# A change to a kernel

A Trainium2 kernel in raw Bass. Each change is traced through the code before it is run; then its result is given, and at the end why.

## The inputs

The reference program's inputs, by name, type and shape:

~~~text
x: float32 [10000, 768]
src: int32 [12500]
dst: int32 [12500]
L0_gnn_norm_g: float32 [768]
L0_gnn_norm_b: float32 [768]
L0_gnn_W1: float32 [768, 768]
L0_gnn_a_src1: float32 [4, 192]
L0_gnn_a_dst1: float32 [4, 192]
L0_gnn_b1: float32 [768]
L0_gnn_W2: float32 [768, 192]
L0_gnn_a_src2: float32 [2, 96]
L0_gnn_a_dst2: float32 [2, 96]
L0_gnn_b2: float32 [192]
L0_gnn_Wu: float32 [960, 768]
L0_gnn_bu: float32 [768]
L1_gnn_W_fc: float32 [64, 64]
L1_gnn_attn_l: float32 [12, 64]
L1_gnn_attn_r: float32 [12, 64]
L1_gnn_W_res: float32 [64, 64]
L2_gnn_W: float32 [768, 768]
L2_gnn_b: float32 [768]
L3_gnn_W1: float32 [768, 768]
L3_gnn_b1: float32 [768]
L3_gnn_W2: float32 [768, 768]
L3_gnn_b2: float32 [768]
~~~

## The kernel

This version passes the check below. Parts that the changes do not touch are left out, as marked.

~~~python
import concourse.bass as bass
from concourse import mybir
from concourse.alu_op_type import AluOpType as ALU
from contextlib import ExitStack
F32 = mybir.dt.float32
F32R = mybir.dt.float32r
BF16 = mybir.dt.bfloat16
I32 = mybir.dt.int32
ACT = mybir.ActivationFunctionType
AX = mybir.AxisListType
P = 128
N = 10000
E = 12500
D = 768
NT = (N + P - 1) // P
LAST_ROWS = N - (NT - 1) * P
GROUP = 4
NC = -(-E // (P * GROUP)) * GROUP
# ... lines 19 to 24 left out
EPS = 1e-5
SLOPE = 0.2
KC = D // P
# ... lines 28 to 30 left out
UNROLL = 4
# ... lines 32 to 34 left out
HB, HX, HC = 198, 196, 10
C1 = 4 * HB
# ... lines 37 to 40 left out
AT_A, AT_B = 98, 138
assert EP * EC == E and NT % UNROLL == 3
class Count:
# ... lines 44 to 49 left out
    def link(self, eng, ins):
        self.n += 1
        ins.then_inc(self.sem, 1)
        eng.wait_ge(self.sem, self.base + self.n)
# ... lines 54 to 92 left out
def tile_rows(ap, t):
    if isinstance(t, int):
        return ap[t * P:t * P + rows_of(t), :]
# ... lines 96 to 101 stand in the diff
    sc1 = dram("sc1", (N, 10))
    h2 = dram("h2", (N, HX))
    out2 = dram("out2", (N, 192))
    u = dram("u", (N, CU))
    x1 = dram("x1", (N, D + 25))
    sc3 = dram("sc3", (N, 25))
    packed2 = dram("packed2", ((NC + 2) * P, 2))
    sources = dram("sources", (NT * P, 1))
    x2 = dram("x2", (2 * N, D))
    x3 = dram("x3", (2 * N, D))
    with ExitStack() as ctx:
        def sb(name, shape, dt=F32):
            return ctx.enter_context(nc.sbuf_tensor(name, shape, dt))
        g = {
            "iota": sb("iota", [P, P]), "ident": sb("ident", [P, P]), "upper": sb("upper", [P, P]),
            "ones": sb("ones", [P, P]), "last_lane": sb("last_lane", [P, 1]), "eps": sb("eps", [P, 1]),
            "own": sb("own", [P, NT]), "dinv": sb("dinv", [P, NT]), "own1": sb("own1", [P, NT]),
            "has_own": sb("has_own", [P, NT]), "has_in": sb("has_in", [P, NT]),
# ... lines 120 to 123 left out
            "one_i": sb("one_i", [P, NT], I32), "sq": sb("sq", [P, NT]), "deg": sb("deg", [P, NT]), "deg_eps": sb("deg_eps", [P, NT]),
            "src2_i": sb("src2_i", [P, NC], I32), "put2_i": sb("put2_i", [P, NC], I32),
            "seg_end2": sb("seg_end2", [P, NC]), "carry_end2": sb("carry_end2", [P, NC]),
            "same_f": sb("same_f", [NC, H_MAX * P]), "same_b": sb("same_b", [NC, H_MAX * P]),
            "cont_f": sb("cont_f", [NC, P]), "cont_b": sb("cont_b", [NC, P]),
# ... lines 129 to 135 stand in the diff
                return mid.enter_context(nc.sbuf_tensor(name, shape, dt))
            g["rows_x"] = mid_sb("rows_x", [P, SC, D + 25])
            g["alpha"], g["own_w"] = mid_sb("alpha", [P, NC, H_MAX]), mid_sb("own_w", [P, NC, H_MAX])
            update_pass(nc, g, a, u, out2, x1, sc3)
            third_layer(nc, g, x1, sc3, agg)
        g["rows"] = sb("rows", [P, S2, D])
        heads_pass(nc, g, a, x1, agg, x2[0:N, :])
# ... lines 143 to 145 left out
        conv_layer(nc, g, "cv", x2, x3[0:N, :], a["L2_gnn_W"], a["L2_gnn_b"], res=x2)
        conv_layer(nc, g, "c3a", x3, x2[0:N, :], a["L3_gnn_W1"], a["L3_gnn_b1"])
        conv_layer(nc, g, "c3b", x2, out, a["L3_gnn_W2"], a["L3_gnn_b2"], res=x3, last=True)
# ... lines 149 to 151 left out
    def to(self, t):
        while self.t < t:
            self.step(self.t)
            self.t += 1
def rest_groups(eng, g, body):
    total = eng.value_load(g["total_i"][0:1, 0:1], min_val=0, max_val=E)
    with eng.If(total > SG * GROUP * P):
        with eng.Fori(0, (NG - SG) // 2) as k:
# ... lines 160 to 166 stand in the diff
        def overlay(name, *makers):
            made, most, base = [], 0, nc.sbuf_base
# ... lines 169 to 175 left out
        T = 2 * NT
        ins = sb("ins", [P, UNROLL, D])
        xn = sb("xn", [P, 2, D])
# ... lines 179 to 186 stand in the diff
        own_e = sb("own_e", [P, NC])
        own_r = sb("own_r", [NC, P])
        pen_rf, pen_rb = sb("pen_rf", [4, NC]), sb("pen_rb", [4, NC])
        cpen_f, cpen_b = sb("cpen_f", [NC, P]), sb("cpen_b", [NC, P])
        (w1_hi, w1_lo), (ring, kept_rows, stage) = overlay(
            "a",
            lambda s: (s("w1_hi", [P, KC, C1], F32R), s("w1_lo", [P, KC, C1], F32R)),
            lambda s: (lambda r: (r[:, 0:GROUP * 2 * C1].rearrange("p (c k f) -> p c k f", c=GROUP, k=2),
                                  r[:, 0:SC * 2 * HX].rearrange("p (c k f) -> p c k f", c=SC, k=2),
                                  s("stage", [P, GROUP, 2, HX])))(s("rows", [P, SC * 2 * HX])))
        (w1, w_st), hots_, (wu_hi, wu_lo) = overlay(
# ... lines 198 to 225 left out
        def prep_tiles(s):
            return {n: s(n, shape, dt) for n, shape, dt in (
                ("hi_f", [EP, EC], F32), ("lo_f", [EP, EC], F32), ("rec", [EP, EC, 2], F32),
                ("diff", [EP, EC], F32), ("same", [EP, EC], F32), ("rank", [EP, EC], F32),
                ("rank_i", [EP, EC], I32), ("ix4", [EP, GROUP], I32), ("rec4", [EP, GROUP, 2], F32),
# ... lines 231 to 237 stand in the diff
        pt.update(prep_tiles(sb))
        pt.update(early)
        pt.update(hots_)
        b_col, g_col, b1_col, c_col = sb("b_col", [P, KC]), sb("g_col", [P, KC]), sb("b1_col", [96, 8]), sb("c_col", [96, 8])
        c_row = const[0:1, 0:D]
        b2_col, w_fc, att_t = sb("b2_col", [P, 2]), sb("w_fc", [64, 64]), sb("att_t", [64, 2, 12])
        turned_ps = ctx.enter_context(nc.psum_tensor("fr_turned_ps", [P, 8, P], F32))
        prods = [ctx.enter_context(nc.psum_tensor(f"fr_prod{i}", [P, 2, 512], F32)) for i in range(2)]
        pa = ctx.enter_context(nc.psum_tensor("fr_pa", [P, 512], F32))
        pb = ctx.enter_context(nc.psum_tensor("fr_pb", [P, 512], F32))
        HALF1 = C1 // 2
        pieces = [(0, 0, HALF1), (1, HALF1, C1)]
        loaded = [sem(f"loaded{j}") for j in range(UNROLL)]
        stored = [sem(f"stored{j}") for j in range(UNROLL)]
        built, turned, hi_done, split_done = sem("built"), sem("turned"), sem("hi_done"), sem("split_done")
        multiplied, prod_read, out_ready = sem("multiplied"), sem("prod_read"), sem("out_ready")
        spread, rooted, shifted = sem("spread"), sem("rooted"), sem("shifted")
        dve_self = sem("dve_self")
        w1_in, w2_in, small_in, wu_in = [sem(f"w1_in{s}") for s in range(KC)], sem("w2_in"), sem("small_in"), sem("wu_in")
# ... lines 257 to 259 left out
        const_ps, const_read, w1_rounded, w1_ready = sem("const_ps"), sem("const_read"), sem("w1_rounded"), sem("w1_ready")
        up_zero, v_made, v_read, wu_made, wu_rounded, wu_ready = (sem("up_zero"), sem("v_made"), sem("v_read"), sem("wu_made"),
                                                                  sem("wu_rounded"), sem("wu_ready"))
# ... lines 263 to 265 left out
        packs, slots, hots, hist, deg_done, deg_root, node_done, sc_stored = (
            sem("packs"), sem("slots"), sem("hots"), sem("hist"), sem("deg_done"), sem("deg_root"), sem("node_done"), sem("sc_stored"))
        zeros, reloaded, rows_done, rows_up, lists_done = (sem("zeros"), sem("reloaded"), sem("rows_done"), sem("rows_up"),
                                                           sem("lists_done"))
        lists_up, own_done = sem("lists_up"), sem("own_done")
# ... lines 271 to 287 left out
                self.r_fetch, self.r_copied = sem(tag + "r_fetch"), sem(tag + "r_copied")
        la, lb = Layer("a_"), Layer("b_")
# ... lines 290 to 295 stand in the diff
        def _(sp):
            sp.dma_start(pt["s_i"][:, :], a["src"].rearrange("(p c) -> p c", p=EP)).then_inc(edges_in, 16)
            sp.dma_start(pt["d_i"][:, :], a["dst"].rearrange("(p c) -> p c", p=EP)).then_inc(edges_in, 16)
            sp.dma_start(w2x[:, :, 0:192], a["L0_gnn_W2"].rearrange("(q p) c -> p q c", p=96)).then_inc(w2_in, 16)
            for s in range(KC):
                sp.dma_start(w1[:, s, :], a["L0_gnn_W1"][s * P:(s + 1) * P, :]).then_inc(w1_in[s], 16)
            with nc.allow_non_contiguous_dma(reason="small transposed loads"):
                for k, name in enumerate(("L0_gnn_a_src1", "L0_gnn_a_dst1")):
                    for h in range(4):
                        sp.dma_start(w2x[:, 2 * h:2 * h + 2, 196 + k], a[name][h, :].rearrange("(q p) -> p q", p=96)).then_inc(att1_in, 16)
# ... lines 306 to 313 stand in the diff
                    sp.wait_ge(out_ready, 2 * t + 2)
                    sp.dma_start(tile_rows(h1, t), outs[0:n, slot, :]).then_inc(stored[slot], 16)
# ... lines 316 to 326 stand in the diff
                                 zrow[0:n, 0:HALF].unsqueeze(1).to_broadcast([n, 2, HALF])).then_inc(zeros, 16)
                if T + 4 - NT <= t < T + 4:
                    n = rows_of(t - (T + 4 - NT))
                    sp.dma_start(tile_rows(x3[N:2 * N, :], t - (T + 4 - NT)).rearrange("n (a f) -> n a f", a=2),
                                 zrow[0:n, 0:HALF].unsqueeze(1).to_broadcast([n, 2, HALF])).then_inc(zeros, 16)
                if 8 <= t < 8 + NT:
                    n = rows_of(t - 8)
                    sp.dma_start(tile_rows(agg, t - 8).rearrange("n (a f) -> n a f", a=2),
                                 zrow[0:n, :].unsqueeze(1).to_broadcast([n, 2, AGG_W // 2])).then_inc(zeros, 16)
                if 0 <= t - 4 < T:
# ... lines 337 to 341 left out
            def store_scores(t):
                sp.wait_ge(out_ready, 2 * t + 2)
                sp.wait_ge(node_done, 1)
                sp.dma_start(tile_rows(sc1, t), sc_o[0:rows_of(t), t, :]).then_inc(sc_stored, 16)
# ... lines 346 to 361 left out
            sp.dma_start(pt["sd_r"][:, :, :], packed[P:P + NC * P, :].rearrange("(c j) w -> c j w", j=P)).then_inc(reloaded, 16)
# ... lines 363 to 370 left out
            sp.dma_start(pt["one_r"][:, :], sources.rearrange("(t p) w -> t (p w)", p=P)).then_inc(named_in, 16)
            sp.dma_start(pt["sd_r"][:, :, :], packed2[P:P + NC * P, :].rearrange("(c j) w -> c j w", j=P)).then_inc(reloaded2, 16)
# ... lines 373 to 382 left out
        def _(pool):
            nc.gpsimd.memset(pt["pad"][:, :], float(FAR)).then_inc(pads, 1)
            nc.gpsimd.memset(g["ident"][:, :], 0.0).then_inc(consts, 1)
            nc.gpsimd.memset(g["ones"][:, :], 1.0).then_inc(consts, 1)
# ... lines 387 to 390 left out
            nc.gpsimd.memset(g["eps"][:, :], EPS).then_inc(consts, 1)
# ... lines 392 to 402 left out
            pool.dma_start(packed.rearrange("(p c) w -> p (c w)", p=P), pt["pad"][:, :]).then_inc(padded, 16)
            pool.dma_start(packed2.rearrange("(p c) w -> p (c w)", p=P), pt["pad"][:, :]).then_inc(padded2, 16)
            pool.dma_start(sources.rearrange("(p c) w -> p (c w)", p=P), pt["pad"][:, 0:NT]).then_inc(padded3, 16)
# ... lines 406 to 428 left out
            for c in range(SC):
                pool.wait_ge(turned, AT_R2 + 4 + c)
# ... lines 431 to 456 left out
            pool.wait_ge(own_done, 1)
            nc.gpsimd.memset(gt["from_src"][:, :, :], 0.0).then_inc(la.zeroed, 1)
            nc.gpsimd.memset(gt["from_dst"][:, :, :], 0.0).then_inc(la.zeroed, 1)
# ... lines 460 to 466 stand in the diff
                nc.gpsimd.tensor_copy(gt["ixr"][:, 0, :], g["src_i"][:, bass.ds(r * GROUP + SC, GROUP)]).then_inc(sm, 1)
                nc.gpsimd.tensor_copy(gt["ixr"][:, 1, :], g["dst_i"][:, bass.ds(r * GROUP + SC, GROUP)]).then_inc(sm, 1)
# ... lines 469 to 509 left out
            for c in range(SC + 2):
                if c < SC:
                    if c >= GROUP:
                        pool.wait_ge(la.ready, 3 * (c - GROUP) + 3)
                    rows_from(h1, ring[:, c % GROUP, 0, :], g["src_i"][:, c:c + 1], la.rows_in[c % GROUP])
                    rows_from(h1, ring[:, c % GROUP, 1, :], g["dst_i"][:, c:c + 1], la.rows_in[c % GROUP])
                if c >= 2:
                    put(la, c - 2, h2, HX)
            for j in range(GROUP):
                pool.wait_ge(la.put[j], 16 * SG)
            sum_rest(la, h1, ring, h2, HX)
            nc.gpsimd.memset(kept_rows[:, :, :, :], 0.0).then_inc(lb.zeroed, 1)
# ... lines 522 to 528 stand in the diff
            pool.wait_ge(lb.scores_in, 32 * SC)
            nc.gpsimd.memset(gt["scr"][:, 1:2], 0.0).then_inc(lb.fetched, 1)
            for c in range(SC):
                put(lb, c, out2, 192)
            for j in range(GROUP):
                pool.wait_ge(lb.put[j], 16 * SG)
            sum_rest(lb, h2, stage, out2, 192)
        @block.vector
        def _(dve):
            v, n = nc.vector, [0]
            def link(made):
                n[0] += 1
                made.then_inc(dve_self, 1)
                dve.wait_ge(dve_self, n[0])
# ... lines 543 to 567 left out
            def fold_low(s):
                dve.wait_ge(w1_rounded, s + 1)
                v.scalar_tensor_tensor(w1_lo[:, s, :], w_st[:, s, :], g_col[:, s:s + 1], w1_hi[:, s, :].bitcast(F32),
                                       ALU.mult, ALU.subtract).then_inc(w1_ready, 1)
            def fold_all():
# ... lines 573 to 575 left out
                for s in range(1, KC, 2):
                    dve.wait_ge(folded, s + 1)
                    v.tensor_copy(w_st[:, s, :].rearrange("p (a f) -> p a f", a=2), prods[s % 2][:, :, 0:HALF1]).then_inc(st_dve, 1)
                    fold_low(s - 1)
                    fold_low(s)
            def fold_const():
                dve.wait_ge(col_ps, 1)
                v.tensor_copy(c_col[:, :], pa[0:96, 400:408]).then_inc(col_read, 1)
                dve.wait_ge(const_ps, 1)
                link(v.tensor_copy(const[:, 0:HALF1], pa[:, 0:HALF1]))
                link(v.tensor_copy(const[:, HALF1:C1], pb[:, 0:HALF1]))
                v.memset(scrap[:, :], 0.0).then_inc(const_read, 1)
            def stat(t):
                s2, slot = t % 2, t % UNROLL
                dve.wait_ge(loaded[slot], 16 * (t // UNROLL + 1))
                if t >= 2:
# ... lines 592 to 609 stand in the diff
                if t >= UNROLL:
                    dve.wait_ge(stored[slot], stored_by(t - UNROLL))
                o = outs[:, slot, :]
                v.tensor_tensor(o.rearrange("p (a f) -> p a f", a=2), prods[t % 2][:, :, 0:HALF1],
                                const[:, :].rearrange("p (a f) -> p a f", a=2), ALU.add).then_inc(prod_read, 1)
                dve.wait_ge(prod_read, t + 1)
                heads = o.rearrange("p (h f) -> p h f", h=4)
                v.tensor_copy(sc_o[:, t, 0:8].rearrange("p (h k) -> p h k", h=4), heads[:, :, 196:198]).then_inc(out_ready, 1)
                v.tensor_reduce(h2_o[:, slot, :], o.rearrange("p (h f) -> p f h", h=4)[:, 0:HX, :], AX.X, ALU.add).then_inc(out_ready, 1)
            def step(t):
                if t + 1 < NT:
                    stat(t + 1)
# ... lines 622 to 628 stand in the diff
            fold_all()
            bg = Steps(step)
# ... lines 631 to 634 left out
            for i in range(EC // HC):
# ... lines 636 to 644 left out
                dve.wait_ge(hots, 3 * i + 2)
                v.tensor_tensor(hi4[:, :, 1, :], hi4[:, :, 0, :], pt["same"][:, cols].unsqueeze(2).to_broadcast([EP, HC, NT]),
# ... lines 647 to 664 stand in the diff
            v.tensor_copy(sc_o[:, :, 9], g["dinv"][:, :]).then_inc(node_done, 1)
            dve.wait_ge(node_done, 1)
# ... lines 667 to 713 left out
            link(v.tensor_scalar(pt["tmp_c"][:, :], pt["dst_c"][:, :], -float(FAR), None, ALU.add))
            link(v.tensor_tensor(pt["tmp_c"][:, :], pt["tmp_c"][:, :], g["last_c"][:, :], ALU.mult))
            link(v.tensor_scalar(pt["tmp_c"][:, :], pt["tmp_c"][:, :], float(FAR), None, ALU.add))
            v.tensor_copy(g["put_i"][:, :], pt["tmp_c"][:, :]).then_inc(lists_done, 1)
# ... lines 718 to 747 left out
            for r in range(3):
                bg.to(AT_V + 2 * r + 1)
                dve.wait_ge(v_made, r + 1)
                v.tensor_copy(vb[:, :, :].rearrange("p k c -> p (k c)")[:, 512 * r:512 * r + 512], pa[:, :]).then_inc(v_read, 1)
# ... lines 752 to 756 left out
                link(v.tensor_tensor(wu[:, s, s * P:(s + 1) * P], wu[:, s, s * P:(s + 1) * P], g["ident"][:, :], ALU.add))
# ... lines 758 to 772 left out
            for s in range(KC):
                bg.to(AT_LO + s + 1)
                dve.wait_ge(wu_rounded, s + 1)
                v.tensor_tensor(wu_lo[:, s, :], wu[:, s, :], wu_hi[:, s, :].bitcast(F32), ALU.subtract).then_inc(wu_ready, 1)
# ... lines 777 to 784 left out
            link(v.tensor_scalar(pt["tmp_c"][:, :], pb[:, 128:128 + NC], float(N - FAR), None, ALU.add))
# ... lines 786 to 806 left out
            link(v.tensor_tensor(pt["tmp_c"][:, :], pt["tmp_c"][:, :], pb[:, 400:400 + NC], ALU.mult))
            link(v.tensor_scalar(pt["tmp_c"][:, :], pt["tmp_c"][:, :], float(FAR), None, ALU.add))
# ... lines 809 to 844 left out
            def weigh(l, H, ssrc, sdst, osrc, at):
# ... lines 846 to 862 left out
                v.tensor_tensor(zor, zor, top, ALU.subtract).then_inc(l.topped, 1)
# ... lines 864 to 952 left out
        def _(act):
# ... lines 954 to 959 left out
            for s in range(KC):
                act.wait_ge(w1_turned, s + 1)
                nc.scalar.activation(w1t[:, :, s * P:(s + 1) * P], (turned_ps[:, :, :], prods[0][:, :, :].rearrange("p a (b c) -> p (a b) c", b=4))[s % 2][0:96],
                                     ACT.Copy).then_inc(w1t_act, 1)
            def fold_high(s):
                act.wait_ge(st_dve if s % 2 else st_act, s // 2 + 1)
                nc.scalar.activation(w1_hi[:, s, :], w_st[:, s, :], ACT.Copy, scale=g_col[:, s:s + 1]).then_inc(w1_rounded, 1)
            def fold_all():
                act.wait_ge(small_in, 48)
                for s in range(0, KC, 2):
                    act.wait_ge(folded, s + 1)
                    nc.scalar.activation(w_st[:, s, :].rearrange("p (a f) -> p a f", a=2), prods[s % 2][:, :, 0:HALF1],
                                         ACT.Copy).then_inc(st_act, 1)
                    if s:
                        fold_high(s - 1)
                    fold_high(s)
                fold_high(KC - 1)
# ... lines 977 to 983 stand in the diff
                act.wait_ge(shifted, t + 1)
                if t >= 2:
                    act.wait_ge(turned, t - 1)
                nc.scalar.activation(xn[:, s2, :], ins[:, t % UNROLL, :], ACT.Identity, bias=shift[:, s2, :],
                                     scale=rstd[:, s2, :]).then_inc(built, 1)
            def high(t):
# ... lines 990 to 1007 stand in the diff
            fold_all()
# ... lines 1009 to 1015 stand in the diff
                nc.scalar.activation(wu_hi[:, s, :], pt["wu"][:, s, :], ACT.Copy).then_inc(wu_rounded, 1)
            def exps(l, H, at):
# ... lines 1018 to 1022 left out
            def keep(l, c, wide):
# ... lines 1024 to 1026 left out
                nc.scalar.activation(gt["sums"][:, c % GROUP, 0:wide], (pa, pb)[c % 2][:, 0:wide], ACT.Copy).then_inc(l.kept, 1)
            def keep_rest(l, wide):
                def body(r):
                    for j in range(GROUP):
                        act.wait_ge(l.r_summed, r * GROUP + (j + 1))
                        nc.scalar.activation(gt["sums"][:, j, 0:wide], (pa, pb)[j % 2][:, 0:wide], ACT.Copy).then_inc(l.r_kept, 1)
# ... lines 1033 to 1047 left out
        def _(pe):
            ident = g["ident"]
# ... lines 1050 to 1052 left out
            nc.tensor.matmul(pb[0:EP, 0:1], pt["before"][0:EP, 0:EP], last_rank, start=True, stop=True)
            nc.tensor.matmul(pb[:, 1:2], g["ones"][0:EP, :], last_rank, start=True, stop=True).then_inc(offset, 1)
            for s in range(KC):
                pe.wait_ge(w1_in[s], 16)
# ... lines 1057 to 1081 left out
            def fold_const():
                pe.wait_ge(bias_read, 1)
                for q in range(8):
                    made = nc.tensor.transpose(pa[0:96, 400 + q:401 + q], c_row[:, 96 * q:96 * q + 96], ident[0:1, 0:1])
                made.then_inc(col_ps, 1)
                pe.wait_ge(col_read, 1)
                for h in range(4):
                    for q in (2 * h, 2 * h + 1):
                        made = nc.tensor.matmul((pa, pb)[h // 2][:, HB * (h % 2):HB * (h % 2) + HB], c_col[:, q:q + 1].to_broadcast([96, P]),
                                                w2x[:, q, :], start=(q == 2 * h), stop=(q == 2 * h + 1 and h > 0), skip_group_check=True)
                    if h == 0:
                        for q in range(8):
                            made = nc.tensor.matmul(pa[:, 0:HX], b1_col[:, q:q + 1].to_broadcast([96, P]), w2x[:, q, 0:HX],
# ... lines 1095 to 1114 stand in the diff
                    pe.wait_ge(w1_ready, KC)
                if t == NT:
                    pe.wait_ge(wu_ready, KC)
                for s in range(KC):
                    for i, (l, w) in enumerate(((hi, w_hi), (hi, w_lo), (lo, w_hi))):
                        for bank, c0, c1 in pieces:
                            made = nc.tensor.matmul(prods[s2][:, bank, 0:c1 - c0], l[:, s2, s, :], w[:, s, c0:c1],
# ... lines 1122 to 1128 stand in the diff
            bg = Steps(step)
            for s in range(KC):
                fold(s)
# ... lines 1132 to 1135 left out
            for i in range(EC // HC):
                bg.to(AT_HIST + 2 * i + 2)
                pe.wait_ge(hots, 3 * (i + 1))
                for c in range(HC):
                    made = nc.tensor.matmul(pa[:, 0:2 * NT], pt["lo_hot"][:, i % 2, c * P:(c + 1) * P],
# ... lines 1141 to 1158 left out
            nc.tensor.matmul(pb[0:NC, 0:1], pt["before"][0:NC, 0:NC], pt["tot2"][:, :], start=True, stop=True)
            nc.tensor.matmul(pb[:, 1:2], g["ones"][0:NC, :], pt["tot2"][:, :], start=True, stop=True).then_inc(offset2, 1)
# ... lines 1161 to 1177 left out
            for p in range(2):
                for c in range(2):
                    made = nc.tensor.matmul((pa, pb)[p][:, 0:HALF1], b2_col[:, c:c + 1].to_broadcast([P, P]),
                                            g["w_up"][:, c, p * HALF1:(p + 1) * HALF1], start=(c == 0), stop=(c == 1))
# ... lines 1182 to 1186 left out
            nc.tensor.transpose(pb[:, 256:256 + NT], pt["one_r"][:, :], ident[0:NT, 0:NT])
            nc.tensor.transpose(pb[:, 0:NC], pt["sd_r"][:, :, 0], idn)
            nc.tensor.transpose(pb[:, 128:128 + NC], pt["sd_r"][:, :, 1], idn).then_inc(lists_up2, 1)
            bg.to(AT_L2 + 2)
            pe.wait_ge(rows_done2, 1)
# ... lines 1192 to 1197 stand in the diff
                if l is la and k == 1:
                    nc.tensor.transpose(pb[0:NC, 384:384 + P], own_e[:, :], ident[:, :])
# ... lines 1200 to 1203 left out
                nc.tensor.transpose(pb[0:NC, 256:256 + H], gt["ze_f"][0:H, :], ident[0:H, 0:H])
                nc.tensor.transpose(pb[0:NC, 288:288 + H], gt["ze_b"][0:H, :], ident[0:H, 0:H]).then_inc(l.carries_up, 1)
# ... lines 1206 to 1256 left out
def update_pass(nc, g, a, u, out2, x1, sc3):
    with ExitStack() as ctx:
        def sb(name, shape, dt=F32):
            return ctx.enter_context(nc.sbuf_tensor("up_" + name, shape, dt))
# ... lines 1261 to 1266 left out
        stats, mv = sb("stats", [P, 2, 2, 6]), sb("mv", [P, 2, 2])
        root, rstd, shift = sb("root", [P, 2, 1]), sb("rstd", [P, 2, 1]), sb("shift", [P, 2, 1])
        turned_ps = ctx.enter_context(nc.psum_tensor("up_turned_ps", [P, 2, 512], F32))
# ... lines 1270 to 1276 left out
        padded, turned, copied, multiplied, prod_read = sem("padded"), sem("turned"), sem("copied"), sem("multiplied"), sem("prod_read")
        halved, spread, rooted, shifted, parted, scored, polished = (
            sem("halved"), sem("spread"), sem("rooted"), sem("shifted"), sem("parted"), sem("scored"), sem("polished"))
# ... lines 1280 to 1294 left out
        def _(sp):
            def step(t, slot, turn):
# ... lines 1297 to 1299 left out
                if at_least(t, UNROLL):
                    sp.wait_ge(turned, t - UNROLL + 1)
                sp.dma_start(o2[0:n, slot, 0:192], tile_rows(out2, t)).then_inc(o2_in[slot], 16)
                if at_least(t, UNROLL):
                    sp.wait_ge(prod_read, t - UNROLL + 1)
# ... lines 1305 to 1307 left out
        def _(dve):
            v = nc.vector
            def end(t, slot, turn):
                s2 = slot % 2
                dve.wait_ge(u_in[slot], turn * 16 + 16)
                dve.wait_ge(multiplied, t + 1)
                v.tensor_tensor(y[:, slot, :].rearrange("p (a f) -> p a f", a=2), prods[s2][:, :, 0:HALFC],
                                ut[:, slot, :].rearrange("p (a f) -> p a f", a=2), ALU.add).then_inc(prod_read, 1)
                dve.wait_ge(prod_read, t + 1)
                v.bn_stats(stats[:, s2, 0, :], y[:, slot, 0:HALF]).then_inc(halved, 1)
                v.bn_stats(stats[:, s2, 1, :], y[:, slot, HALF:D]).then_inc(halved, 1)
                dve.wait_ge(halved, t * 2 + 2)
                v.memset(scrap[:, :], 0.0)
                v.bn_aggr(mv[:, s2, :], stats[:, s2, :, :].rearrange("p a s -> p (a s)")).then_inc(spread, 1)
            def shift_of(t, slot, turn):
                s2 = slot % 2
                dve.wait_ge(rooted, t + 1)
                if at_least(t, 1):
                    dve.wait_ge(polished, t)
                v.reciprocal(rstd[:, s2, :], root[:, s2, :]).then_inc(shifted, 1)
                dve.wait_ge(shifted, t * 2 + 1)
# ... lines 1329 to 1346 left out
        def _(act):
# ... lines 1348 to 1356 left out
            def polish(t, slot, turn):
# ... lines 1358 to 1362 left out
                nc.scalar.activation(x_o[:, slot, 0:D], y[:, slot, 0:D], ACT.Identity, bias=shift[:, s2, :],
                                     scale=rstd[:, s2, :]).then_inc(polished, 1)
# ... lines 1365 to 1392 left out
                    made = nc.tensor.transpose(turned_ps[:, slot % 2, k * P:(k + 1) * P], o2[:, slot, k * P:(k + 1) * P], g["ident"][:, :])
# ... lines 1394 to 1411 left out
def third_layer(nc, g, x1, sc3, agg):
# ... lines 1413 to 1415 left out
    with ExitStack() as ctx:
        def sb(name, shape, dt=F32):
            return ctx.enter_context(nc.sbuf_tensor("l1_" + name, shape, dt))
# ... lines 1419 to 1436 left out
        pa = ctx.enter_context(nc.psum_tensor("l1_pa", [P, 512], F32))
        pb = ctx.enter_context(nc.psum_tensor("l1_pb", [P, 512], F32))
# ... lines 1439 to 1448 left out
        cleared, rows_in, dst_in, spread, repeated = (sem("cleared"), sem("rows_in"), sem("dst_in"), sem("spread"),
# ... lines 1450 to 1463 left out
        ident = g["ident"]
# ... lines 1465 to 1523 left out
            def link(made):
                n[0] += 1
                made.then_inc(dve_self, 1)
                dve.wait_ge(dve_self, n[0])
# ... lines 1528 to 1805 left out
def heads_pass(nc, g, a, x1, agg, x2):
    H, F = 12, D
    with ExitStack() as ctx:
        def sb(name, shape, dt=F32):
            return ctx.enter_context(nc.sbuf_tensor("hds_" + name, shape, dt))
# ... lines 1811 to 1814 left out
        hi = sb("hi", [P, 2, 2 * KC, P])
        x_o = sb("x_o", [P, UNROLL, D])
        w_st = sb("w_st", [P, 2, P])
        stats, mv = sb("stats", [P, 2, 2, 6]), sb("mv", [P, 2, 2])
        root, rstd, shift = sb("root", [P, 2, 1]), sb("rstd", [P, 2, 1]), sb("shift", [P, 2, 1])
        scrap, scrap_p = sb("scrap", [P, 1]), sb("scrap_p", [P, 1])
        turned_ps = ctx.enter_context(nc.psum_tensor("hds_turned_ps", [P, 2 * KC, P], F32))
        prods = [ctx.enter_context(nc.psum_tensor(f"hds_prod{i}", [P, 2, 512], F32)) for i in range(2)]
        loaded = [sem(f"loaded{j}") for j in range(UNROLL)]
        more_in = [sem(f"more_in{j}") for j in range(UNROLL)]
        stored = [sem(f"stored{j}") for j in range(UNROLL)]
        w_up, w_turned, cleared, indexed, owned, scaled, built = sem("w_up"), sem("w_turned"), sem("cleared"), sem("indexed"), sem("owned"), sem("scaled"), sem("built")
        turned, hi_done, multiplied, prod_read = sem("turned"), sem("hi_done"), sem("multiplied"), sem("prod_read")
        halved, spread, rooted, shifted, polished = sem("halved"), sem("spread"), sem("rooted"), sem("shifted"), sem("polished")
# ... lines 1829 to 1839 left out
        def _(pool):
# ... lines 1841 to 1848 left out
            def scale(t, slot, turn):
# ... lines 1850 to 1874 left out
                v.scalar_tensor_tensor(own_w[:, slot % 2, :], more[:, slot, F:F + H], g["has_in"][:, bass.ds(t, 1)],
                                       g["has_own"][:, bass.ds(t, 1)].to_broadcast([P, H]), ALU.mult, ALU.add).then_inc(owned, 1)
# ... lines 1877 to 1879 left out
                v.scalar_tensor_tensor(x[:, s2, :], more[:, slot, 0:F], g["has_in"][:, bass.ds(t, 1)], x[:, s2, :],
                                       ALU.mult, ALU.add).then_inc(built, 1)
# ... lines 1882 to 1916 left out
        def _(act):
# ... lines 1918 to 1922 left out
            def root_of(t, slot, turn):
                act.wait_ge(spread, t + 1)
                nc.scalar.activation(root[:, slot % 2, :], mv[:, slot % 2, 1:2], ACT.Sqrt, bias=g["deg_eps"][:, bass.ds(t, 1)],
                                     scale=g["deg"][:, bass.ds(t, 1)]).then_inc(rooted, 1)
            def polish(t, slot, turn):
# ... lines 1928 to 1931 left out
                nc.scalar.activation(x_o[:, slot, :], y[:, s2, :], ACT.Identity, bias=shift[:, s2, :],
                                     scale=rstd[:, s2, :]).then_inc(polished, 1)
# ... lines 1934 to 1964 left out
                    nc.tensor.transpose(turned_ps[:, KC + s, :], row[:, slot, s * P:(s + 1) * P], g["ident"][:, :])
                pe.wait_ge(built, t + 1)
                for s in range(KC):
                    made = nc.tensor.transpose(turned_ps[:, s, :], x[:, slot % 2, s * P:(s + 1) * P], g["ident"][:, :])
# ... lines 1969 to 1986 left out
def conv_layer(nc, g, tag, table, out, weights, bias, res=None, last=False):
    with ExitStack() as ctx:
        def sb(name, shape, dt=F32):
            return ctx.enter_context(nc.sbuf_tensor(f"{tag}_{name}", shape, dt))
# ... lines 1991 to 2003 left out
        hi, lo = sb("hi", [P, 2, KC, P], F32R), sb("lo", [P, 2, KC, P], F32R)
        outs = sb("outs", [P, UNROLL, D])
        scrap, scrap_p = sb("scrap", [P, 1]), sb("scrap_p", [P, 1])
        stats, mv = sb("stats", [P, 2, 2, 6]), sb("mv", [P, 2, 2])
        root, rstd, shift = sb("root", [P, 2, 1]), sb("rstd", [P, 2, 1]), sb("shift", [P, 2, 1])
        w_hi, w_lo, const = g["w_hi"], g["w_lo"], g["w_const"]
        turned_ps = ctx.enter_context(nc.psum_tensor(f"{tag}_turned_ps", [P, 8, P], F32))
        prods = [ctx.enter_context(nc.psum_tensor(f"{tag}_prod{i}", [P, 2, 512], F32)) for i in range(2)]
        loaded = [sem(f"loaded{j}") for j in range(UNROLL)]
        more_in = [sem(f"more_in{j}") for j in range(UNROLL)]
        stored = [sem(f"stored{j}") for j in range(UNROLL)]
        indexed, scaled, built = sem("indexed"), sem("scaled"), sem("built")
        turned, hi_done, split_done = sem("turned"), sem("hi_done"), sem("split_done")
        multiplied, prod_read, summed = sem("multiplied"), sem("prod_read"), sem("summed")
        halved, spread, rooted, shifted, polished = sem("halved"), sem("spread"), sem("rooted"), sem("shifted"), sem("polished")
# ... lines 2019 to 2105 left out
                v.scalar_tensor_tensor(x[:, s2, :], more[:, slot, :], g["has_in"][:, bass.ds(t, 1)], x[:, s2, :],
                                       ALU.mult, ALU.add).then_inc(built, 1)
# ... lines 2108 to 2125 left out
                v.scalar_tensor_tensor(ys, res_in[:, slot, :], g["sq"][:, bass.ds(t, 1)], ys, ALU.mult, ALU.add).then_inc(summed, 1)
# ... lines 2127 to 2151 left out
        def _(act):
# ... lines 2153 to 2169 left out
            def scale(t, slot, turn):
# ... lines 2171 to 2179 left out
            def root_of(t, slot, turn):
# ... lines 2181 to 2183 left out
                else:
                    nc.scalar.activation(root[:, slot % 2, :], mv[:, slot % 2, 1:2], ACT.Sqrt, bias=g["deg_eps"][:, bass.ds(t, 1)],
                                         scale=g["deg"][:, bass.ds(t, 1)]).then_inc(rooted, 1)
            def polish(t, slot, turn):
# ... lines 2188 to 2194 left out
                if norm:
                    nc.scalar.activation(outs[:, slot, :], y[:, s2, :], ACT.Identity, bias=shift[:, s2, :],
                                         scale=rstd[:, s2, :]).then_inc(polished, 1)
                else:
                    nc.scalar.activation(outs[:, slot, :], y[:, s2, :], ACT.Relu,
                                         scale=g["dinv"][:, bass.ds(t, 1)]).then_inc(polished, 1)
# ... lines 2201 to 2253 left out
                    made = nc.tensor.transpose(turned_ps[:, s, :], x[:, slot % 2, s * P:(s + 1) * P], g["ident"][:, :])
# ... lines 2255 to 2289 left out
~~~

## The check

Each version is built for the chip and then run in the instruction-level simulator with its race detector on. The run must end, and the outputs must be finite and agree with the reference within bounds. A version can fail by a data race, a semaphore race, a deadlock, NaN or inf, wrong values, a read of memory that it has not written, or a refusal by the build. The simulator fills memory that was never written with NaN and refuses most reads of bytes that still belong to an earlier tile.

## Change 1, to the kernel above

~~~diff
--- before.py
+++ after.py
@@ -96,6 +96,7 @@
     return ap[bass.ds(t * P, P), :]
 def build(nc, a, out):
     dram = lambda name, shape, dt=F32: nc.dram_tensor(name, shape, dt, kind="Internal").ap()
+    stash = dram("stash", (NT, 2, P, KC * P))
     packed = dram("packed", ((NC + 2) * P, 2))
     agg = dram("agg", (N, AGG_W))
     h1 = dram("h1", (N, C1))
@@ -129,7 +130,7 @@
             "row_f": sb("row_f", [H_MAX, NC]), "row_b": sb("row_b", [H_MAX, NC]),
             "w_up": sb("w_up", [P, 2, CU]), "v_sum": sb("v_sum", [P, 24]),
         }
-        first_layers(nc, g, a, packed, packed2, sources, agg, h1, sc1, h2, out2, u, x2, x3)
+        first_layers(nc, g, a, stash, packed, packed2, sources, agg, h1, sc1, h2, out2, u, x2, x3)
         g["more"], g["w_h"] = sb("more", [P, UNROLL, AGG_W]), sb("w_h", [P, 2, P])
         with ExitStack() as mid:
             def mid_sb(name, shape, dt=F32):
@@ -160,7 +161,7 @@
             for j in (0, 1):
                 with eng.If(total > k * (2 * GROUP * P) + (SG + j) * GROUP * P):
                     body(k * 2 + j)
-def first_layers(nc, g, a, packed, packed2, sources, agg, h1, sc1, h2, out2, u, x2, x3):
+def first_layers(nc, g, a, stash, packed, packed2, sources, agg, h1, sc1, h2, out2, u, x2, x3):
     with ExitStack() as ctx:
         def sb(name, shape, dt=F32):
             return ctx.enter_context(nc.sbuf_tensor("fr_" + name, shape, dt))
@@ -179,8 +180,8 @@
         hi, lo = sb("hi", [P, 2, KC, P], F32R), sb("lo", [P, 2, KC, P], F32R)
         outs = sb("outs", [P, UNROLL, C1])
         h2_o, sc_o = sb("h2_o", [P, UNROLL, HX]), sb("sc_o", [P, NT, 10])
-        stats, mv = sb("stats", [P, 2, 2, 6]), sb("mv", [P, 2, 2])
-        root, rstd, shift = sb("root", [P, 2, 1]), sb("rstd", [P, 2, 1]), sb("shift", [P, 2, 1])
+        stats, mv = sb("stats", [P, 2, 2, 6]), sb("mv", [P, NT, 2])
+        root, rstd, shift = sb("root", [P, NT, 1]), sb("rstd", [P, 2, 1]), sb("shift", [P, 2, 1])
         scrap = sb("scrap", [P, 1])
         const = sb("const", [P, C1])
         zrow = sb("zrow", [P, AGG_W // 2])
@@ -231,7 +232,7 @@
                 ("pad", [P, (NC + 2) * 2], F32),
                 ("dst_c", [P, NC], F32), ("sd_r", [NC, P, 2], F32), ("prv", [NC, 1], F32), ("nxt", [NC, 1], F32),
                 ("carry_r", [NC, 1], F32),
-                ("tmp_c", [P, NC], F32), ("deg", [P, NT], F32), ("node", [P, NT], F32), ("node_f", [P, NT], F32), ("one_r", [NT, P], F32),
+                ("tmp_c", [P, NC], F32), ("node", [P, NT], F32), ("node_f", [P, NT], F32), ("one_r", [NT, P], F32),
                 ("all_f", [NC, 1], F32), ("all_b", [NC, 1], F32),
                 ("before", [P, P], F32), ("scr_p", [P, 8], F32))}
         (w1t, w2x, att2, early), pt, gt = overlay("c", setup_tiles, late_tiles, graph_tiles)
@@ -290,6 +291,15 @@
         block = ctx.enter_context(nc.Block())
         def tile_of(t):
             return t if t < NT else t - NT
+        stashed = w1_in[0:2]
+        def stashed_by(t):
+            return 16 + 32 * (t // 2 + 1)
+        def again_by(t):
+            k = t - NT
+            return 16 * len(range(k % 2, NT, UNROLL)) + 32 * (k // 2 + 1)
+        def turned_again(t):
+            k = (t - NT) % 2
+            return ins[:, 2 * k, :], ins[:, 2 * k + 1, :]
         def stored_by(t):
             return sum(48 if s < NT else 16 for s in range(t % UNROLL, t + 1, UNROLL))
         @block.sync
@@ -306,8 +316,21 @@
             def load(t):
                 slot, n = t % UNROLL, rows_of(tile_of(t))
                 if t >= UNROLL:
-                    sp.wait_ge(built if t - UNROLL < NT else turned, t - UNROLL + 1)
+                    sp.wait_ge(built, t - UNROLL + 1)
                 sp.dma_start(ins[0:n, slot, :], tile_rows(a["x"], tile_of(t))).then_inc(loaded[slot], 16)
+            def stash_turned(t):
+                sp.wait_ge(split_done, t + 1)
+                for i, half in enumerate((hi, lo)):
+                    sp.dma_start(stash[t, i], half[:, t % 2, :, :].bitcast(F32).rearrange("p s n -> p (s n)")).then_inc(stashed[t % 2], 16)
+            def load_turned(t):
+                k = t - NT
+                sp.wait_ge(stashed[k % 2], stashed_by(k))
+                if k < 2:
+                    sp.wait_ge(built, NT)
+                else:
+                    sp.wait_ge(hi_done, NT + 2 * (k - 1))
+                for i, half in enumerate(turned_again(t)):
+                    sp.dma_start(half, stash[k, i]).then_inc(loaded[k % 2], 16)
             def store(t):
                 slot, n = t % UNROLL, rows_of(tile_of(t))
                 if t < NT:
@@ -316,11 +339,15 @@
                     sp.dma_start(tile_rows(h2, t), h2_o[0:n, slot, :]).then_inc(stored[slot], 16)
                     sp.dma_start(tile_rows(out2, t), h2_o[0:n, slot, 0:192]).then_inc(stored[slot], 16)
                 else:
-                    sp.wait_ge(prod_read, t + 1)
+                    sp.wait_ge(out_ready, t + NT + 1)
                     sp.dma_start(tile_rows(u, t - NT), outs[0:n, slot, :]).then_inc(stored[slot], 16)
             def step(t):
-                if t < T:
+                if 0 <= t - 3 < NT:
+                    stash_turned(t - 3)
+                if t < NT:
                     load(t)
+                elif t < T:
+                    load_turned(t)
                 if 8 <= t < 8 + NT:
                     n = rows_of(t - 8)
                     sp.dma_start(tile_rows(x2[N:2 * N, :], t - 8).rearrange("n (a f) -> n a f", a=2),
@@ -460,7 +487,7 @@
             nc.gpsimd.memset(ring[:, :, :, :], 0.0).then_inc(la.zeroed, 1)
             pool.wait_ge(la.zeroed, 3)
             for c in range(SC):
-                pool.wait_ge(turned, NT + 5 + 2 * c // 3)
+                pool.wait_ge(multiplied, NT + 3 + 2 * c // 3)
                 rows_from(sc1, gt["from_src"][:, c, :], g["src_i"][:, c:c + 1], la.scores_in)
                 rows_from(sc1, gt["from_dst"][:, c, :], g["dst_i"][:, c:c + 1], la.scores_in)
             def index_rest(r, sm, base):
@@ -522,7 +549,7 @@
             nc.gpsimd.memset(stage[:, :, :, :], 0.0).then_inc(lb.zeroed, 1)
             pool.wait_ge(lb.zeroed, 2)
             for c in range(SC):
-                pool.wait_ge(turned, AT_B - 10 + c // 2)
+                pool.wait_ge(multiplied, AT_B - 12 + c // 2)
                 rows_from(h2, kept_rows[:, c, 0, :], g["src_i"][:, c:c + 1], lb.scores_in)
                 rows_from(h2, kept_rows[:, c, 1, :], g["dst_i"][:, c:c + 1], lb.scores_in)
             fetch_rest(lb, h2, stage, 192, 4)
@@ -592,18 +619,26 @@
                     dve.wait_ge(built, t - 1)
                 v.bn_stats(stats[:, s2, 0, :], ins[:, slot, 0:HALF])
                 link(v.bn_stats(stats[:, s2, 1, :], ins[:, slot, HALF:D]))
-                v.bn_aggr(mv[:, s2, :], stats[:, s2, :, :].rearrange("p a s -> p (a s)")).then_inc(spread, 1)
+                v.bn_aggr(mv[:, t, :], stats[:, s2, :, :].rearrange("p a s -> p (a s)")).then_inc(spread, 1)
             def shift_of(t):
                 s2 = t % 2
                 dve.wait_ge(rooted, t + 1)
-                link(v.reciprocal(rstd[:, s2, :], root[:, s2, :]))
-                v.scalar_tensor_tensor(shift[:, s2, :], mv[:, s2, 0:1], -1.0, rstd[:, s2, :], ALU.mult, ALU.mult).then_inc(shifted, 1)
+                link(v.reciprocal(rstd[:, s2, :], root[:, t, :]))
+                v.scalar_tensor_tensor(shift[:, s2, :], mv[:, t, 0:1], -1.0, rstd[:, s2, :], ALU.mult, ALU.mult).then_inc(shifted, 1)
             def low(t):
                 dve.wait_ge(hi_done, t + 1)
                 if t >= 2:
                     dve.wait_ge(multiplied, t - 1)
                 s2 = t % 2
                 v.tensor_tensor(lo[:, s2, :, :], turned_ps[:, 0:KC, :], hi[:, s2, :, :].bitcast(F32), ALU.subtract).then_inc(split_done, 1)
+            def end_again(t):
+                slot = t % UNROLL
+                if t == NT:
+                    dve.wait_ge(const_ps, 2)
+                    link(v.tensor_copy(const[:, 0:HALF1], pa[:, 0:HALF1]))
+                    link(v.tensor_copy(const[:, HALF1:C1], pb[:, 0:HALF1]))
+                dve.wait_ge(prod_read, t + 1)
+                v.scalar_tensor_tensor(outs[:, slot, :], const[:, :], mv[:, t - NT, 0:1], outs[:, slot, :], ALU.mult, ALU.add).then_inc(out_ready, 1)
             def end(t):
                 slot = t % UNROLL
                 dve.wait_ge(multiplied, t + 1)
@@ -622,7 +657,9 @@
                     shift_of(t + 1)
                 if 0 <= t - 2 < NT:
                     end(t - 2)
-                if t < T:
+                if NT <= t - 2 < T:
+                    end_again(t - 2)
+                if t < NT:
                     low(t)
             stat(0)
             shift_of(0)
@@ -647,18 +684,17 @@
                                 ALU.mult).then_inc(hots, 1)
             bg.to(AT_NODE)
             dve.wait_ge(hist, EC // HC)
-            v.tensor_scalar(pt["deg"][:, :], pa[:, 0:NT], 1.0, None, ALU.add).then_inc(deg_done, 1)
+            v.tensor_scalar(g["deg"][:, :], pa[:, 0:NT], 1.0, None, ALU.add).then_inc(deg_done, 1)
             link(v.tensor_copy(g["own"][:, :], pa[:, NT:2 * NT]))
             link(v.tensor_scalar(g["own1"][:, :], g["own"][:, :], 1.0, None, ALU.add))
             link(v.tensor_scalar(g["has_own"][:, :], g["own"][:, :], 1.0, None, ALU.min))
-            link(v.tensor_tensor(g["has_in"][:, :], pt["deg"][:, :], g["own1"][:, :], ALU.subtract))
+            link(v.tensor_tensor(g["has_in"][:, :], g["deg"][:, :], g["own1"][:, :], ALU.subtract))
             link(v.tensor_scalar(g["has_in"][:, :], g["has_in"][:, :], 1.0, None, ALU.min))
             link(v.tensor_scalar(pt["node_f"][:, :], g["has_in"][:, :], -float(FAR), float(FAR), ALU.mult, ALU.add))
             link(v.tensor_tensor(pt["node_f"][:, :], pt["node_f"][:, :], pt["node"][:, :], ALU.add))
             link(v.tensor_copy(g["in_i"][:, :], pt["node_f"][:, :]))
             bg.to(AT_NODE + 1)
-            link(v.tensor_copy(g["deg"][:, :], pt["deg"][:, :]))
-            link(v.tensor_scalar(g["deg_eps"][:, :], pt["deg"][:, :], EPS, None, ALU.mult))
+            link(v.tensor_scalar(g["deg_eps"][:, :], g["deg"][:, :], EPS, None, ALU.mult))
             dve.wait_ge(deg_root, 1)
             link(v.reciprocal(g["dinv"][:, :], g["sq"][:, :]))
             link(v.tensor_copy(sc_o[:, :, 8], g["own"][:, :]))
@@ -977,7 +1013,7 @@
             def root_of(t):
                 s2 = t % 2
                 act.wait_ge(spread, t + 1)
-                nc.scalar.activation(root[:, s2, :], mv[:, s2, 1:2], ACT.Sqrt, bias=g["eps"][:, 0:1]).then_inc(rooted, 1)
+                nc.scalar.activation(root[:, t, :], mv[:, t, 1:2], ACT.Sqrt, bias=g["eps"][:, 0:1]).then_inc(rooted, 1)
             def normalise(t):
                 s2 = t % 2
                 root_of(t)
@@ -990,18 +1026,29 @@
                 act.wait_ge(turned, t + 1)
                 if t >= 2:
                     act.wait_ge(multiplied, t - 1)
+                    act.wait_ge(stashed[t % 2], stashed_by(t - 2))
                 nc.scalar.activation(hi[:, t % 2, :, :], turned_ps[:, 0:KC, :], ACT.Copy).then_inc(hi_done, 1)
+            def halves_again(t):
+                k = t - NT
+                act.wait_ge(loaded[k % 2], again_by(t))
+                act.wait_ge(multiplied, t - 1)
+                if k < 2:
+                    act.wait_ge(stashed[t % 2], stashed_by(t - 2))
+                for half, src in zip((hi, lo), turned_again(t)):
+                    nc.scalar.activation(half[:, t % 2, :, :].rearrange("p s n -> p (s n)"), src, ACT.Copy).then_inc(hi_done, 1)
             def copy_out(t):
                 slot = t % UNROLL
                 act.wait_ge(multiplied, t + 1)
                 act.wait_ge(stored[slot], stored_by(t - UNROLL))
                 nc.scalar.activation(outs[:, slot, :].rearrange("p (a f) -> p a f", a=2), prods[t % 2][:, :, 0:HALF1],
-                                     ACT.Copy).then_inc(prod_read, 1)
+                                     ACT.Copy, scale=root[:, t - NT, :]).then_inc(prod_read, 1)
             def step(t):
                 if t + 1 < NT:
                     normalise(t + 1)
-                if t < T:
+                if t < NT:
                     high(t)
+                elif t < T:
+                    halves_again(t)
                 if NT <= t - 2 < T:
                     copy_out(t - 2)
             normalise(0)
@@ -1009,7 +1056,7 @@
             bg = Steps(step)
             bg.to(AT_NODE + 1)
             act.wait_ge(deg_done, 1)
-            nc.scalar.activation(g["sq"][:, :], pt["deg"][:, :], ACT.Sqrt).then_inc(deg_root, 1)
+            nc.scalar.activation(g["sq"][:, :], g["deg"][:, :], ACT.Sqrt).then_inc(deg_root, 1)
             for s in range(KC):
                 bg.to(AT_LO + s)
                 act.wait_ge(wu_made, 1)
@@ -1095,20 +1142,19 @@
                                                     start=False, stop=(q == 7), skip_group_check=True)
                 made.then_inc(const_ps, 1)
             def turn_over(t):
-                if t < NT:
-                    pe.wait_ge(built, t + 1)
-                else:
-                    pe.wait_ge(loaded[t % UNROLL], 16 * (t // UNROLL + 1))
+                pe.wait_ge(built, t + 1)
                 if t >= 1:
                     pe.wait_ge(split_done, t)
                 for s in range(KC):
-                    src = xn[:, t % 2, s * P:(s + 1) * P] if t < NT else ins[:, t % UNROLL, s * P:(s + 1) * P]
-                    made = nc.tensor.transpose(turned_ps[:, s, :], src, ident[:, :])
+                    made = nc.tensor.transpose(turned_ps[:, s, :], xn[:, t % 2, s * P:(s + 1) * P], ident[:, :])
                 made.then_inc(turned, 1)
             def multiply(t):
                 s2 = t % 2
                 w_hi, w_lo = (w1_hi, w1_lo) if t < NT else (wu_hi, wu_lo)
-                pe.wait_ge(split_done, t + 1)
+                if t < NT:
+                    pe.wait_ge(split_done, t + 1)
+                else:
+                    pe.wait_ge(hi_done, NT + 2 * (t - NT + 1))
                 if t >= 2:
                     pe.wait_ge(prod_read, t - 1)
                 if t == 0:
@@ -1122,7 +1168,7 @@
                                                     start=(s == 0 and i == 0), stop=(s == KC - 1 and i == 2))
                 made.then_inc(multiplied, 1)
             def step(t):
-                if t < T:
+                if t < NT:
                     turn_over(t)
                 if 0 <= t - 1 < T:
                     multiply(t - 1)
@@ -1192,6 +1238,15 @@
             nc.tensor.matmul(pb[:, 200:200 + NC], pt["carry_r"][:, :].to_broadcast([NC, P]), idn, start=True, stop=True)
             nc.tensor.transpose(pb[:, 300:300 + NC], pt["end_r"][:, :], idn)
             nc.tensor.transpose(pb[:, 400:400 + NC], pt["is_last"][:, :], idn).then_inc(rows_up2, 1)
+            bg.to(NT + 1)
+            pe.wait_ge(own_done, 1)
+            pe.wait_ge(wu_ready, KC)
+            for p in range(2):
+                for s in range(KC):
+                    for i, w in enumerate((wu_hi, wu_lo)):
+                        made = nc.tensor.matmul((pa, pb)[p][:, 0:HALF1], g["ones"][:, :].bitcast(F32R), w[:, s, p * HALF1:(p + 1) * HALF1],
+                                                start=(s == 0 and i == 0), stop=(s == KC - 1 and i == 1))
+            made.then_inc(const_ps, 1)
             def hop(l, k, H, at):
                 bg.to(at + 1)
                 pe.wait_ge(l.edges, k)
~~~

### Trace

1. Inventory in diff order.
 - New DRAM `stash` (NT, 2, P, 768), passed to `first_layers`.
 - `mv` and `root` grow to NT entries; `pt["deg"]` goes, `g["deg"]` replaces it.
 - `stashed = w1_in[0:2]`, with count helpers and `turned_again` (pairs of `ins` slots).
 - SP: `load` waits on `built` only; `stash_turned` and `load_turned` are new; the late `store` waits on `out_ready`.
 - Pool: two waits move from `turned` to `multiplied`.
 - DVE: per-tile `mv`/`root`, new `end_again`, `low` only for t < NT.
 - ACT: `high` also waits on `stashed`; new `halves_again`; `copy_out` is scaled by `root`.
 - PE: `turn_over` only for t < NT; late `multiply` waits on `hi_done`; new ones-matmuls into `pa`/`pb` raise `const_ps` again.

2. Arithmetic. NT = 79, T = 158. The first pass has xn = (x - mean)/root, so x·wu = root·(xn·wu) + mean·colsum(wu). `copy_out` applies `scale=root[:, t - NT, :]`; the ones-matmuls sum `wu_hi` and `wu_lo` over 768 rows; `end_again` adds `const * mv[:, t-NT, 0:1]`. The values are right. The grown statistics add about 77·3·4 = 924 bytes per partition and the removed `deg` can give back up to 316; small growth.

3. Stash counts. `w1_in[0]` holds 16 after the weight load, and PE waits for 16 before tile 0 is transposed, so stash increments come later. Tile 0 brings it to 48 = `stashed_by(0)`; tile 2 to 80; tile 78 to 16 + 32·40 = 1296. Can two tiles be in flight on one semaphore? `high(t)` waits for `stashed_by(t - 2)` before writing `hi`, and the stash of t needs `split_done` t+1, which follows `high(t)`. Only one pair is in flight, and the full count is awaited, as the Trainium skill's page on DMA requires. `low(t)` follows `hi_done`, so `lo` is covered too.

4. Reload counts. k=0: 16·20 + 32 = 352 on `loaded[0]`; slot 0 had tiles 0..76, 20 loads. k=1: also 352, tiles 1..77. k=78: 320 + 32·40 = 1600. Slots: even k uses `ins` 0,1 and odd k uses 2,3. k=0,1 wait `built` 79, hence all statistics and normalisations are done. k=2 waits `hi_done` 79+2 = 81, both copies of k=0. The DRAM read of k=0 waits for 48 on `stashed[0]`. No overlap remains.

5. Are `hi`/`lo` overwritten early at the boundary? `halves_again(79)` writes slot 1: it waits `multiplied` 78 (tile 77) and `stashed_by(77)`. `halves_again(80)` waits `multiplied` 79 and `stashed_by(78)`. SP issues those stashes at steps 80 and 81, ahead of `load_turned(80)` and `load_turned(81)`; the latter needs `halves_again(79)` and the stash of tile 2. No cycle there.

6. `out_ready`: 158 after the first pass; `end_again(79)` makes it 159 = 79 + 79 + 1. Tile 157 needs 237 and gets it. `outs` is rewritten after `stored_by(t-4)`, and the store follows the in-place DVE result.

7. PSUM `pa`/`pb`. PE writes them after `bg.to(NT + 1)` and `own_done`; DVE copies them in `end_again(79)`, DVE step 81. `hop` first writes `pb` after `bg.to(100)` and `l.edges`. The lines that raise `own_done` and most of those that read `pb` before it are left out. The use requires `own_done` to be raised before DVE step 81. `g["ones"].bitcast(F32R)` reads exact ones from a memset; the Trainium skill does not say whether a rounding producer is demanded.

8. Pool waits. `multiplied` is monotonic through 158, so AT_B-12+c//2 is reachable. The unchanged `turned, AT_R2 + 4 + c` now has a ceiling of 79; AT_R2 is left out, though it precedes the second list work, itself before PE's `bg.to(NT + 1)`.

9. `prod_read` has two producers: DVE `end(t)` for tiles 0..78 and ACT `copy_out(t)` from 79. Is ACT's first increment ordered after DVE's last? Before the change, `copy_out(79)` is in ACT step 81, after `high(81)`, which waits `turned` 82. PE's `turn_over(81)` waits `split_done` 81, that is `low(80)`, in DVE step 80 behind `end(78)`. So the old chain DVE → PE → ACT ordered them.

10. The same path after the change. `low(79)` and `low(80)` are gone, and so are `turn_over(80)` and `turn_over(81)`. ACT step 81 runs `halves_again(81)`: `loaded[0]` >= again_by(81) = 320+64 = 384, and `multiplied` >= 80. `load_turned(81)` needs `hi_done` 81 and stash 2; SP's earlier stash 78 needs `split_done` 79, from `low(78)` in DVE step 78. SP step 80 stores tile 76, needing `end(76)`. `multiply(79)` needs `hi_done` 81 and `prod_read` 78, from `end(77)`. `copy_out(79)` adds `stored_by(75)`. None names `end(78)`, in DVE step 80.

11. Could `own_done` restore the order? PE passes it before `multiply(79)`. It includes `end(78)` only if DVE had run exactly through step 80 before raising it; step 81 would already be blocked on `const_ps` 2. The deciding lines are left out. No printed line ties `own_done` to DVE step 80, while the old pool gating (`NT + 5`) sits after it without fixing that point.

12. Consequence. With `prod_read` at 78, ACT's increment for tile 79 can make 79. `end(78)`'s own `dve.wait_ge(prod_read, 79)` then passes on ACT's increment while its add is unfinished, and `multiply(80)`, which waits for 79, may write `prods[0]` while DVE still reads tile 78 there. In the likely timing DVE is first, so the numbers agree; the defect is that either increment can meet the wait.

13. Ranking: the unordered DVE and ACT increments of `prod_read` at the hand-over lead. A data race on `prods[0]` is its consequence on rarer schedules. A deadlock around `own_done` and a refusal of the F32R bitcast are lesser risks on unseen ground. The forecast is a semaphore race on `prod_read`, unless `own_done` happens to come after DVE step 80.

Verdict before the run: it fails with a semaphore race (chance of passing: 30 in 100).

### Result

The version failed with a semaphore race.

~~~text
SemaphoreRace: Activation (I-7290) increments semaphore 113:fr_prod_read from 79 to 80 and is not ordered after DVE (I-5308)'s wait for it >= 79, which can be met by DVE (I-5306) (incremented it to 79) and also by this update: on hardware the wait may pass after either.
~~~

## Trying a fix

Steps 10 and 12 found this: I-7290 is `copy_out(79)`'s increment to 80, and I-5306 and I-5308 are `end(78)`'s add and its wait for 79. ACT needs an edge from behind that wait; `out_ready` at 158, raised last by `end(78)`, supplies it.

~~~diff
--- before.py
+++ after.py
@@ -1041,4 +1041,6 @@
                 act.wait_ge(multiplied, t + 1)
                 act.wait_ge(stored[slot], stored_by(t - UNROLL))
+                if t == NT:
+                    act.wait_ge(out_ready, 2 * NT)
                 nc.scalar.activation(outs[:, slot, :].rearrange("p (a f) -> p a f", a=2), prods[t % 2][:, :, 0:HALF1],
                                      ACT.Copy, scale=root[:, t - NT, :]).then_inc(prod_read, 1)
~~~

Both `out_ready` increments of `end(78)` follow its wait for `prod_read`, so ACT's first increment is now ordered behind that wait; later ones follow on ACT. `end_again(79)` cannot raise `out_ready` before `copy_out(79)` finishes. The wait makes ACT step 81 need DVE step 80, as the older `low(80)` chain did, so a new cycle is unlikely. The remaining risk is a second fault later in the run, around `pa`, `pb` or the pool waits on left-out lines. Chance of passing: 80 in 100.

The patched version passed the check.

The run confirms that the added wait cures the fault in the simulator; the patched version was not run on a chip. Waiting for 158 orders slightly more than needed: 157, which the `tensor_copy` into `sc_o` raises after the `prod_read` wait, would do. What is given up is the overlap of `copy_out(79)` with the end of `end(78)`, its `tensor_reduce` included. All parts of the change stay.

## Why change 1 failed

One rule decides the case: an increment that a wait did not count is safe when it is ordered after that wait, or after the increments that the wait counted. ACT's first increment had neither order. Before the change, `high(81)` waiting for `turned` 82 supplied it, through PE's wait on `split_done` 81.

A chip is exposed as well (not run). With ACT first, DVE can read `outs` before its own add has landed; the Trainium skill's VectorE page says that a same-engine read after write needs a semaphore. `multiply(80)` can also write `prods[0]` under DVE's read, which its PSUM page calls a collision.

The trace in hindsight. The forecast was right, and for the real cause. Steps 9 and 10 decided it, with the old chain and then its loss, and step 12 named the exact pair.

Step 11 rested on left-out lines. The message settles that `own_done` does not supply the order. Steps 7 and 8 left doubts about the `pa`/`pb` hand-over, the F32R bitcast of `g["ones"]` and the wait on AT_R2; the patched version keeps all three and meets the check. The possible race on `prods[0]` in step 12 follows from the same gap, and the repair closes it.

To carry over. When a change removes work from later trips of a pipeline, and one semaphore passes from one engine's increments to another's there, trace whether the second's first increment is still ordered after each wait that does not count it, or after the increments which that wait counts. A wait lost with the removed work may have been the only link.
